# A change to a kernel

A Trainium2 kernel in raw Bass. Each change is traced through the code before it is run; then its result is given, and at the end why.

## The inputs

From the reference program:

~~~python
kernel_name = 'mk_adaln_d1_jaxref_r4_e2a5cf'
~~~

The reference program's inputs, by name, type and shape:

~~~text
L0_attn_hidden_states: float32 [4, 1024, 256]
L0_attn_Wq: float32 [1024, 256]
L0_attn_Wk: float32 [1024, 256]
L0_attn_Wv: float32 [1024, 256]
L0_attn_Wa: float32 [16, 256]
L0_attn_ba: float32 [16]
L0_attn_Wb: float32 [16, 256]
L0_attn_bb: float32 [16]
L0_attn_conv_q_w: float32 [1024, 1, 4]
L0_attn_conv_q_b: float32 [1024]
L0_attn_conv_k_w: float32 [1024, 1, 4]
L0_attn_conv_k_b: float32 [1024]
L0_attn_conv_v_w: float32 [1024, 1, 4]
L0_attn_conv_v_b: float32 [1024]
L0_attn_Wg: float32 [1024, 256]
L0_attn_bg: float32 [1024]
L0_attn_Wo: float32 [256, 1024]
L0_ffn_router_w: float32 [8, 256]
L0_ffn_w1: float32 [8, 512, 256]
L0_ffn_b1: float32 [8, 512]
L0_ffn_w2: float32 [8, 256, 512]
L0_ffn_b2: float32 [8, 256]
L0_c: float32 [4, 256]
L0_wmod: float32 [256, 1536]
~~~

## The kernel

This version passes the check below. Parts that the changes do not touch are left out, as marked.

~~~python
from contextlib import ExitStack
import concourse.bass as bass
from concourse import mybir
ALU = mybir.AluOpType
ACT = mybir.ActivationFunctionType
F32 = mybir.dt.float32
AX_X = mybir.AxisListType.X
P = 128
B, T, D = 4, 1024, 256
H, DH = 16, 64
C = H * DH
E, F = 8, 512
DC = D // P
M = C // P
FC = F // P
NT = T // P
G = 512
GH = T // G
GT = G // P
CLIP = 5.0
LN_EPS = 1e-5
# ... lines 22 to 28 stand in the diff
        def ps_in(stack):
            return lambda name, shape: stack.enter_context(nc.psum_tensor(name, shape, F32))
        def sem(name):
            return top.enter_context(nc.semaphore(name))
        sb = sb_in(top)
        ident = sb("ident", [P, P])
        ones2 = sb("ones2", [P, P])
# ... lines 36 to 52 stand in the diff
        experts(nc, sem, w1, b1, w2, h2T, comb, acc)
        finish(nc, sem, gates, x1, acc, out)
def modulation(nc, top, sem, cT, wmod, rw, ident_d, ones2_d, ident, ones2, modT, gates, rw_sb):
    s_load, s_silu, s_bc = sem("mod_loaded"), sem("mod_silu"), sem("mod_spread")
    s_col, s_row, s_v = sem("mod_columns"), sem("mod_rows"), sem("mod_vector")
    with ExitStack() as st:
        c_sb = st.enter_context(nc.sbuf_tensor("c_sb", [P, DC, B], F32))
        sc = st.enter_context(nc.sbuf_tensor("silu_c", [P, DC, B], F32))
        scb = st.enter_context(nc.sbuf_tensor("silu_c_spread", [P, DC, B, P], F32))
        wm = st.enter_context(nc.sbuf_tensor("wmod_sb", [P, DC, 6 * D], F32))
        absg = st.enter_context(nc.sbuf_tensor("gate_size", [P, 2 * B * D], F32))
        sgn = st.enter_context(nc.sbuf_tensor("gate_sign", [P, 2 * B * D], F32))
        raw = st.enter_context(nc.sbuf_tensor("gate_raw", [P, 2 * B * D], F32))
        ones = st.enter_context(nc.sbuf_tensor("ones_row", [P, P], F32))
        pm = st.enter_context(nc.psum_tensor("pm", [P, 12, B], F32))
        pg = st.enter_context(nc.psum_tensor("pg", [P, 2 * B, D], F32))
        block = st.enter_context(nc.Block())
        @block.sync
        def _(sp):
            sp.dma_start(c_sb[:], cT).then_inc(s_load, 16)
            sp.dma_start(wm[:], wmod).then_inc(s_load, 16)
            sp.dma_start(ident[:], ident_d).then_inc(s_load, 16)
            sp.dma_start(ones2[:], ones2_d).then_inc(s_load, 16)
            sp.dma_start(rw_sb[:], rw).then_inc(s_load, 16)
            sp.wait_ge(s_load, 80)
        @block.scalar
        def _(act):
            act.wait_ge(s_load, 80)
            nc.scalar.activation(sc[:], c_sb[:], ACT.Silu).then_inc(s_silu, 1)
# ... lines 82 to 138 left out
        block = st.enter_context(nc.Block())
        @block.sync
        def _(sp):
            for b in range(B):
                sp.dma_start(xs[:, b * NT:(b + 1) * NT, :], x[:, b * NT:(b + 1) * NT, :]).then_inc(s_x, 16)
        @block.scalar
        def _(act):
            act.wait_ge(s_ag, B * NT + 1)
            nc.scalar.activation(sd[:], mv[:, :, 1], ACT.Sqrt, bias=eps[:, 0:1]).then_inc(s_sq, 1)
# ... lines 148 to 181 left out
def gate_scalars(nc, sem, wab, bab, hT, ab_s):
    s_w, s_p, s_a, s_o = sem("ab_weights"), sem("ab_product"), sem("ab_sigmoid"), sem("ab_stored")
    with ExitStack() as st:
        w = st.enter_context(nc.sbuf_tensor("wab_sb", [P, DC, 2 * H], F32))
        bias = st.enter_context(nc.sbuf_tensor("bab_sb", [2 * H, 1], F32))
        ab = st.enter_context(nc.sbuf_tensor("ab", [2 * H, B, T], F32))
        pa = st.enter_context(nc.psum_tensor("pa", [P, 2, G], F32))
        block = st.enter_context(nc.Block())
        @block.sync
        def _(sp):
            sp.dma_start(w[:], wab).then_inc(s_w, 16)
            sp.dma_start(bias[:], bab).then_inc(s_w, 16)
            sp.wait_ge(s_a, B * GH)
            sp.dma_start(ab_s, ab[:]).then_inc(s_o, 16)
            sp.wait_ge(s_o, 16)
        @block.scalar
        def _(act):
            act.wait_ge(s_w, 32)
            for g in range(B * GH):
                act.wait_ge(s_p, g + 1)
                nc.scalar.activation(ab[:].rearrange("h b t -> h (b t)")[:, g * G:(g + 1) * G],
                                     pa[0:2 * H, g % 2, :], ACT.Sigmoid, bias=bias[:, 0:1]).then_inc(s_a, 1)
        @block.tensor
        def _(pe):
            pe.wait_ge(s_w, 32)
            for g in range(B * GH):
                if g >= 2:
                    pe.wait_ge(s_a, g - 1)
                for dc in range(DC):
# ... lines 211 to 216 stand in the diff
    s_k, s_o, s_z = sem("p_kn"), sem("p_stored"), sem("p_zero")
    s_r, s_tick, s_st = sem("p_recip"), sem("p_tick"), sem("p_unit_stored")
    with ExitStack() as st:
        w = st.enter_context(nc.sbuf_tensor("wqkv_sb", [P, 2, 3, DC, P], F32))
        cw = st.enter_context(nc.sbuf_tensor("convp_sb", [P, 2, 3, 5], F32))
        raw = st.enter_context(nc.sbuf_tensor("raw", [P, 4 + T], F32))
        tap = st.enter_context(nc.sbuf_tensor("tap", [P, T], F32))
        res = st.enter_context(nc.sbuf_tensor("res", [P, 3, T], F32))
        sq = st.enter_context(nc.sbuf_tensor("sq", [P, T], F32))
        tick2 = st.enter_context(nc.sbuf_tensor("p_tick2", [P, 8], F32))
        tick = st.enter_context(nc.sbuf_tensor("p_tick", [P, 8], F32))
        pp = st.enter_context(nc.psum_tensor("pp", [P, 2, T], F32))
        pn = st.enter_context(nc.psum_tensor("pn", [P, T], F32))
        block = st.enter_context(nc.Block())
        NB = M * B
        @block.gpsimd
        def _(pool):
            with pool.Fori(0, M) as m:
                pool.wait_ge(s_tap, 1 + m * (B * 3))
                pool.wait_ge(s_tick, 1 + m * (2 * B + 1))
                nc.gpsimd.tensor_tensor(tick[:], ones2[:, 0:8], ones2[:, 0:8], ALU.add).then_inc(s_tick, 1)
                pool.dma_start(w[:, 0], wqkv[bass.ds(m, 1)].rearrange("a p n c k -> (a p) n c k")).then_inc(s_w, 16)
                pool.dma_start(cw[:, 0], convp[bass.ds(m, 1)].rearrange("a p n k -> (a p) n k")).then_inc(s_w, 16)
                for b in range(B):
                    pool.wait_ge(s_silu, 1 + m * (3 * B) + 3 * (b + 1))
                    pool.wait_ge(s_k, 1 + m * B + (b + 1))
                    pool.wait_ge(s_tick, 1 + m * (2 * B + 1) + (2 * b + 1))
                    nc.gpsimd.tensor_tensor(tick[:], ones2[:, 0:8], ones2[:, 0:8], ALU.add).then_inc(s_tick, 1)
                    for n in range(3):
                        pool.dma_start(qkv_s[n, b, bass.ds(m, 1)].rearrange("a p t -> (a p) t"),
                                     res[:, n, :]).then_inc(s_o, 16)
# ... lines 248 to 253 left out
        def _(act):
# ... lines 255 to 343 left out
    s_ab, s_in, s_d, s_y, s_o = sem("s_ab"), sem("s_in"), sem("s_step"), sem("s_y"), sem("s_out")
# ... lines 345 to 347 left out
        S = st.enter_context(nc.sbuf_tensor("state", [P, HI, DH], F32))
        W = st.enter_context(nc.sbuf_tensor("outer", [P, HI, DH], F32))
        r = st.enter_context(nc.sbuf_tensor("seen", [P, HI], F32))
        u = st.enter_context(nc.sbuf_tensor("update", [P, HI], F32))
# ... lines 352 to 357 left out
        block = st.enter_context(nc.Block())
# ... lines 359 to 438 left out
    s_y = [sem("o_y_even"), sem("o_y_odd")]
    s_w, s_gp, s_g = sem("o_weights"), sem("o_gate_product"), sem("o_gate")
    s_m, s_op, s_t, s_x1 = sem("o_gated"), sem("o_product"), sem("o_scaled"), sem("o_x1")
# ... lines 442 to 447 left out
        tmp = st.enter_context(nc.sbuf_tensor("o_tmp", [P, 2, D], F32))
        pg = st.enter_context(nc.psum_tensor("o_pg", [P, 2, G], F32))
        po = st.enter_context(nc.psum_tensor("o_po", [P, 2, G], F32))
        block = st.enter_context(nc.Block())
# ... lines 452 to 464 left out
        def _(act):
            act.wait_ge(s_w, 64)
            for i in range(NG * M):
                act.wait_ge(s_gp, i + 1)
                if i >= 2:
                    act.wait_ge(s_m, i - 1)
                nc.scalar.activation(g_sb[:, i % 2, :], pg[:, i % 2, :], ACT.Silu,
                                     bias=bg_sb[:, i % M:i % M + 1]).then_inc(s_g, 1)
# ... lines 473 to 514 left out
    N = B * NT
    s_b, s_st, s_ag, s_sq = sem("n_loaded"), sem("n_stats"), sem("n_moments"), sem("n_root")
    s_n, s_t, s_e, s_l = sem("n_normed"), sem("n_turned"), sem("n_kept"), sem("n_logits")
    s_v, s_x, s_c, s_cc = sem("n_vector"), sem("n_exp"), sem("n_comb_turned"), sem("n_comb_kept")
    s_b2, s_a = sem("n_bias"), sem("n_acc")
# ... lines 520 to 537 left out
        block = st.enter_context(nc.Block())
        NG = B * GH
        def wide(ap):
            return ap.rearrange("p (n a) -> p n a", a=1).broadcast_to([P, N, E])
        @block.sync
        def _(sp):
            sp.dma_start(b2_sb[:], b2).then_inc(s_b, 16)
        @block.scalar
        def _(act):
            act.wait_ge(s_ag, N + 1)
            nc.scalar.activation(sd[:], mv[:, :, 1], ACT.Sqrt, bias=eps[:, 0:1]).then_inc(s_sq, 1)
            act.wait_ge(s_v, E + 11)
            nc.scalar.activation(ex[:, 1, :], ex[:, 0, :], ACT.Exp).then_inc(s_x, 1)
# ... lines 551 to 643 left out
    s_w = [sem("e_weights_even"), sem("e_weights_odd")]
    s_h, s_g, s_y, s_a = sem("e_up"), sem("e_gelu"), sem("e_down"), sem("e_acc")
# ... lines 646 to 651 left out
        py = st.enter_context(nc.psum_tensor("py", [P, 4, G], F32))
        block = st.enter_context(nc.Block())
        NG = B * GH
        @block.sync
        def _(sp):
            for e in range(E):
                if e >= 2:
                    sp.wait_ge(s_y, 1 + (e - 1) * NG * GT)
                sp.dma_start(w1_sb[:, e % 2], w1[e]).then_inc(s_w[e % 2], 16)
                sp.dma_start(w2_sb[:, e % 2], w2[e]).then_inc(s_w[e % 2], 16)
                sp.dma_start(b1_sb[:, e % 2], b1[e]).then_inc(s_w[e % 2], 16)
# ... lines 663 to 720 left out
def finish(nc, sem, gates, x1, acc, out):
    s_m, s_a, s_o = sem("f_scaled"), sem("f_sum"), sem("f_stored")
    with ExitStack() as st:
        block = st.enter_context(nc.Block())
        @block.sync
        def _(sp):
            for b in range(B):
                sp.wait_ge(s_a, (b + 1) * NT)
                sp.dma_start(out[:, b * NT:(b + 1) * NT, :], acc[:, b * NT:(b + 1) * NT, :]).then_inc(s_o, 16)
            sp.wait_ge(s_o, 16 * B)
        @block.vector
        def _(dve):
            for i in range(B * NT):
                nc.vector.tensor_tensor(acc[:, i, :], acc[:, i, :], gates[:, 1, i // NT, :], ALU.mult).then_inc(s_m, 1)
            for i in range(B * NT):
                dve.wait_ge(s_m, i + 1)
                nc.vector.tensor_tensor(acc[:, i, :], acc[:, i, :], x1[:, i, :], ALU.add).then_inc(s_a, 1)
def kernel(**inputs):
    import numpy as np
    import concourse.bacc as bacc
    from concourse.bass_utils import run_bass_kernel_spmd
    a = {k[3:]: np.asarray(v) for k, v in inputs.items()}
    def cols(w):
        return w.T.reshape(w.shape[1] // P, P, w.shape[0]).transpose(1, 0, 2)
    wqkv = np.stack([cols(a["attn_W" + n]).reshape(P, DC, M, P) for n in "qkv"])
    convp = np.stack([np.concatenate([a[f"attn_conv_{n}_w"].reshape(C, 4), a[f"attn_conv_{n}_b"].reshape(C, 1)], 1)
# ... lines 747 to 752 stand in the diff
        "cT": a["c"].T.reshape(DC, P, B).transpose(1, 0, 2),
        "wmod": a["wmod"].reshape(DC, P, 6 * D).transpose(1, 0, 2),
        "wqkv": wqkv.transpose(3, 1, 0, 2, 4),
        "convp": convp.transpose(1, 2, 0, 3),
        "wg": cols(a["attn_Wg"]),
        "bg": a["attn_bg"].reshape(M, P).T,
        "wab": cols(np.concatenate([a["attn_Wa"], a["attn_Wb"]], 0)),
        "bab": np.concatenate([a["attn_ba"], a["attn_bb"]]).reshape(2 * H, 1),
        "wo": cols(a["attn_Wo"]),
        "rw": cols(a["ffn_router_w"]),
        "w1": np.stack([cols(w) for w in a["ffn_w1"]]),
        "b1": a["ffn_b1"].reshape(E, FC, P).transpose(0, 2, 1),
        "w2": np.stack([cols(w) for w in a["ffn_w2"]]),
# ... lines 766 to 771 stand in the diff
    for name, v in arrays.items():
        v = np.ascontiguousarray(v)
        feeds[name + "_in"] = v
        args.append(nc.dram_tensor(name + "_in", v.shape, F32, kind="ExternalInput").ap())
    args.append(nc.dram_tensor("out_0", (P, B * NT, D), F32, kind="ExternalOutput").ap())
    args.append(nc.dram_tensor("qkv_scratch", (3, B, M, P, T), F32, kind="Internal").ap())
    args.append(nc.dram_tensor("ab_scratch", (2 * H, B, T), F32, kind="Internal").ap())
# ... lines 779 to 783 left out
~~~

## The check

Each version is built for the chip and then run in the instruction-level simulator with its race detector on. The run must end, and the outputs must be finite and agree with the reference within bounds. A version can fail by a data race, a semaphore race, a deadlock, NaN or inf, wrong values, a read of memory that it has not written, or a refusal by the build. The simulator fills memory that was never written with NaN and refuses most reads of bytes that still belong to an earlier tile.

## Change 1, to the kernel above

~~~diff
--- before.py
+++ after.py
@@ -22,7 +22,7 @@
 NORM_EPS = 1e-12
 SA, CA, GA, SB, CB, GB = range(6)
 def adaln_delta_moe(nc, x, cT, wmod, wqkv, convp, wg, bg, wab, bab, wo, rw, w1, b1, w2, b2,
-                    ident_d, ones2_d, out, qkv_s, ab_s, y_s):
+                    ident_d, ones2_d, tri_d, mask_d, bab_row, out, qkv_s, ab_s, y_s):
     with ExitStack() as top:
         def sb_in(stack):
             return lambda name, shape: stack.enter_context(nc.sbuf_tensor(name, shape, F32))
@@ -36,17 +36,25 @@
         modT = sb("modT", [P, 12, B])
         gates = sb("gates", [P, 2, B, D])
         rw_sb = sb("rw_sb", [P, DC, E])
+        modulation(nc, top, sem, cT, wmod, rw, ident_d, ones2_d, ident, ones2, modT, gates, rw_sb)
+        hT = sb("hT", [P, DC, B * T])
+        norm_first(nc, sem, x, ident, modT, hT)
+        gate_scalars(nc, sem, wab, bab, hT, ab_s)
+        with ExitStack() as st:
+            fmax = sb_in(st)("fmax", [P, 1])
+            flag = st.enter_context(nc.sbuf_tensor("flag", [P, 1], mybir.dt.int32))
+            with ExitStack() as st2:
+                la, bt = sb_in(st2)("log_alpha", [P, B * NT, H]), sb_in(st2)("beta_tok", [P, B * NT, H])
+                gate_logs(nc, sem, wab, bab_row, hT, la, bt)
+                delta_fast(nc, sem, ident, wqkv, convp, tri_d, mask_d, hT, la, bt, ab_s, y_s, fmax)
+            judge(nc, sem, fmax, flag)
+            clipped = nc.values_load(flag[0:1, 0:1], min_val=0, max_val=1)
+            with nc.If(clipped > 0):
+                project(nc, sem, wqkv, convp, ones2, hT, qkv_s)
+                scan(nc, sem, ones2, qkv_s, ab_s, y_s)
         x1 = sb("x1", [P, B * NT, D])
-        modulation(nc, top, sem, cT, wmod, rw, ident_d, ones2_d, ident, ones2, modT, gates, rw_sb)
-        with ExitStack() as attn:
-            asb = sb_in(attn)
-            hT = asb("hT", [P, DC, B * T])
-            norm_first(nc, sem, x, ident, modT, hT)
-            gate_scalars(nc, sem, wab, bab, hT, ab_s)
-            project(nc, sem, wqkv, convp, ones2, hT, qkv_s)
-            scan(nc, sem, ones2, qkv_s, ab_s, y_s)
-            attn_out(nc, sem, x, y_s, wg, bg, wo, hT, gates, x1)
-        h2T = sb("h2T", [P, DC, B * T])
+        attn_out(nc, sem, x, y_s, wg, bg, wo, hT, gates, x1)
+        h2T = hT
         comb = sb("comb", [P, B * NT, E])
         acc = sb("acc", [P, B * NT, D])
         norm_second(nc, sem, ident, modT, rw_sb, b2, x1, h2T, comb, acc)
@@ -211,6 +219,587 @@
                     last = nc.tensor.matmul(pa[0:2 * H, g % 2, :], w[:, dc, :], hT[:, dc, g * G:(g + 1) * G],
                                             start=(dc == 0), stop=(dc == DC - 1))
                 last.then_inc(s_p, 1)
+def gate_logs(nc, sem, wab, bab_row, hT, la, bt):
+    s_w, s_p, s_z, s_a, s_m = (sem("gl_weights"), sem("gl_product"), sem("gl_logits"), sem("gl_act"),
+                               sem("gl_mins"))
+    N = B * NT
+    with ExitStack() as st:
+        w = st.enter_context(nc.sbuf_tensor("gl_w", [P, DC, 2 * H], F32))
+        bias = st.enter_context(nc.sbuf_tensor("gl_bias", [P, 2 * H], F32))
+        z = st.enter_context(nc.sbuf_tensor("gl_z", [P, N, 2 * H], F32))
+        az = st.enter_context(nc.sbuf_tensor("gl_abs", [P, N, H], F32))
+        pz = st.enter_context(nc.psum_tensor("gl_pz", [P, N, 2 * H], F32))
+        block = st.enter_context(nc.Block())
+        @block.sync
+        def _(sp):
+            sp.dma_start(w[:], wab).then_inc(s_w, 16)
+            sp.dma_start(bias[:], bab_row.broadcast_to([P, 2 * H])).then_inc(s_w, 16)
+        @block.tensor
+        def _(pe):
+            pe.wait_ge(s_w, 32)
+            for i in range(N):
+                for dc in range(DC):
+                    last = nc.tensor.matmul(pz[:, i, :], hT[:, dc, i * P:(i + 1) * P], w[:, dc, :],
+                                            start=(dc == 0), stop=(dc == DC - 1))
+            last.then_inc(s_p, 1)
+        @block.vector
+        def _(dve):
+            dve.wait_ge(s_w, 32)
+            dve.wait_ge(s_p, 1)
+            brow = bias[:].rearrange("p (a h) -> p a h", a=1).broadcast_to([P, N // 2, 2 * H])
+            for i in range(2):
+                nc.vector.tensor_tensor(z[:, i * N // 2:(i + 1) * N // 2, :], pz[:, i * N // 2:(i + 1) * N // 2, :],
+                                        brow, ALU.add).then_inc(s_z, 1)
+            dve.wait_ge(s_z, 2)
+            nc.vector.tensor_scalar(la[:], z[:, :, 0:H], 0.0, None, ALU.min).then_inc(s_m, 1)
+            dve.wait_ge(s_a, 4)
+            dve.wait_ge(s_m, 1)
+            nc.vector.tensor_tensor(la[:], la[:], az[:], ALU.subtract).then_inc(s_m, 1)
+            dve.wait_ge(s_m, 2)
+        @block.scalar
+        def _(act):
+            act.wait_ge(s_z, 2)
+            nc.scalar.activation(bt[:], z[:, :, H:2 * H], ACT.Sigmoid).then_inc(s_a, 1)
+            nc.scalar.activation(az[:], z[:, :, 0:H], ACT.Abs).then_inc(s_a, 1)
+            act.wait_ge(s_a, 2)
+            nc.scalar.activation(az[:], az[:], ACT.Exp, scale=-1.0).then_inc(s_a, 1)
+            act.wait_ge(s_a, 3)
+            nc.scalar.activation(az[:], az[:], ACT.Ln, bias=1.0).then_inc(s_a, 1)
+TRI64, TRI32, AFTER64, CHUNK0, CHUNK1 = range(5)
+CH = 64
+HB = 32
+NCH = T // CH
+NN = 2 * NT * 2
+NG_K = 4
+LIMIT = 4.99
+def delta_fast(nc, sem, ident, wqkv, convp, tri_d, mask_d, hT, la, bt, ab_s, y_s, fmax):
+    (s_turn, s_c, s_w, s_ar) = (sem("d_turn"), sem("d_const"), sem("d_weights"), sem("d_alpha_rows"))
+    (s_proj, s_raw, s_tap, s_tp, s_silu) = (sem("d_proj"), sem("d_raw"), sem("d_taps"), sem("d_tap_part"),
+                                            sem("d_silu"))
+    (s_sel, s_lm, s_sm, s_pd, s_ex) = (sem("d_select"), sem("d_masked_logs"), sem("d_small_sums"), sem("d_log_sums"),
+                                       sem("d_exp"))
+    (s_kt, s_ktok, s_vt, s_v0, s_ksq) = (sem("d_k_turned"), sem("d_k_kept"), sem("d_v_turned"), sem("d_v0"),
+                                         sem("d_k_square"))
+    (s_n2, s_rt, s_sc, s_km) = (sem("d_norm2"), sem("d_norm"), sem("d_scalars"), sem("d_kmax"))
+    (s_em, s_ec, s_y0) = (sem("d_masked_decay"), sem("d_decay_c"), sem("d_y0_khat"))
+    (s_kk, s_T, s_kq, s_AT) = (sem("d_kk"), sem("d_T"), sem("d_kq"), sem("d_AT"))
+    (s_x0, s_tq, s_sub, s_xt) = (sem("d_x_one"), sem("d_T_turned"), sem("d_subst"), sem("d_X_turned"))
+    (s_p1, s_p1e, s_p2, s_p2e) = (sem("d_join1"), sem("d_join1_kept"), sem("d_join2"), sem("d_join2_kept"))
+    (s_yk, s_yke, s_g, s_q) = (sem("d_yk"), sem("d_yk_kept"), sem("d_gamma_rows"), sem("d_q_decayed"))
+    (s_U, s_Ue, s_S, s_Se, s_y, s_ye) = (sem("d_u"), sem("d_u_kept"), sem("d_s"), sem("d_s_kept"), sem("d_y"),
+                                         sem("d_y_kept"))
+    (s_ua, s_z, s_zt, s_m, s_r, s_end, s_o) = (sem("d_u_abs"), sem("d_z"), sem("d_z_turned"), sem("d_bound"),
+                                               sem("d_bound_max"), sem("d_end"), sem("d_stored"))
+    s_mx = sem("d_max")
+    TURNS = (B // 2) * M
+    U6 = [(n, b2) for n in (1, 0, 2) for b2 in range(2)]
+    with ExitStack() as st:
+        def sb(name, *shape):
+            return st.enter_context(nc.sbuf_tensor("d_" + name, [P, *shape], F32))
+        tri = sb("tri", 5, P)
+        msk = sb("msk", 2 * HB + CH)
+        mask_d32, mask_o32, mask_t64 = msk[:, 0:HB], msk[:, HB:2 * HB], msk[:, 2 * HB:]
+        w = sb("w", 3, DC, P)
+        cw = sb("cw", 3, 5)
+        raw = sb("raw", 2, 4 + T)
+        tap = sb("tap", 2, T)
+        qT, kT, vT = sb("qT", 2, T), sb("kT", 2, T), sb("vT", 2, T)
+        res = [qT, kT, vT]
+        yT = vT
+        lsu, bsu = sb("lsu", NN), sb("bsu", NN)
+        ktok = sb("ktok", NN, DH)
+        L = [sb("L0", NN, CH), sb("L1", NN, CH)]
+        R = [sb("R0", NN, DH), sb("R1", NN, DH)]
+        KG = [sb("KG0", NN, DH), sb("KG1", NN, DH)]
+        QA = [sb("QA0", NN, CH), sb("QA1", NN, CH)]
+        ksq = KG[0]
+        Lm_t = R[0]
+        Pp, Xn = sb("Pp", NN, HB), sb("Xn", NN, HB)
+        Lm_d, Lm_o = Pp, Xn
+        ex4 = sb("ex4", 4, NN)
+        Ed, Eo = sb("Ed", NN, HB), sb("Eo", NN, HB)
+        Y0 = tap[:].rearrange("p a (n c) -> p (a n) c", c=DH)
+        Z = KG
+        Ua = ktok
+        Td, To, Tq, X = sb("Td", NN, HB), sb("To", NN, HB), sb("Tq", HB, HB), sb("X", HB, HB)
+        tmp = Td
+        arow = sb("arow", 2, T)
+        grow = raw[:, :, 4:]
+        n2, rt, rn, brn, cc, yc = (sb("n2", NN), sb("rt", NN), sb("rn", NN), sb("brn", NN), sb("cc", NN),
+                                   sb("yc", NN))
+        kmax = sb("kmax", NN, NG_K)
+        zero = sb("zero", CH)
+        msc = tap
+        fm = sb("fm", 8)
+        fone = sb("fone", 1)
+        ps = st.enter_context(nc.psum_tensor("d_ps", [P, 8, G], F32))
+        SA_, SB_, SC_, SD_ = ps[:, 0:2], ps[:, 2:4], ps[:, 4:6], ps[:, 6:8]
+        def nview(pair, width):
+            return pair.rearrange("p a (n c) -> p (a n) c", c=width)
+        half = [slice(0, CH), slice(CH, P)]
+        def hview(pair):
+            return pair.rearrange("p h (t c) -> p t h c", c=CH)
+        def by_head(ap):
+            return ap.rearrange("p (t h) c -> p t h c", h=2)
+        def tile_heads(buf, rows, t8):
+            return buf[rows].rearrange("p (b t h) c -> p b t (h c)", b=2, h=2)[:, :, t8, :]
+        def wide(ap, n, width):
+            return ap.rearrange("p (n a) -> p n a", a=1).broadcast_to([ap.shape[0], n, width])
+        def mwide(ap, n):
+            return ap.rearrange("p (a c) -> p a c", a=1).broadcast_to([P, n, ap.shape[1]])
+        block = st.enter_context(nc.Block())
+        def turns(eng, body):
+            with eng.Fori(0, B // 2) as bp:
+                with eng.Fori(0, M) as m:
+                    body(bp, m, bp * M + m)
+        @block.sync
+        def _(sp):
+            sp.dma_start(tri[:], tri_d).then_inc(s_c, 16)
+            sp.dma_start(msk[:], mask_d).then_inc(s_c, 16)
+            sp.sem_inc(s_turn, 1)
+            for su in range(TURNS):
+                bp, m = su // M, su % M
+                sp.dma_start(w[:], wqkv[m]).then_inc(s_w, 16)
+                sp.dma_start(cw[:], convp[m]).then_inc(s_w, 16)
+                for b2 in range(2):
+                    for h in range(2):
+                        sp.dma_start(arow[h * DH:(h + 1) * DH, b2, :],
+                                     ab_s[2 * m + h, 2 * bp + b2:2 * bp + b2 + 1, :].broadcast_to([DH, T])
+                                     ).then_inc(s_ar, 16)
+                sp.wait_ge(s_ye, 4 * (su + 1))
+                for b2 in range(2):
+                    sp.dma_start(y_s[2 * bp + b2, m], yT[:, b2, :]).then_inc(s_o, 16)
+                sp.wait_ge(s_o, 32 * (su + 1))
+                sp.wait_ge(s_end, su + 1)
+                sp.sem_inc(s_turn, 1)
+        @block.scalar
+        def _(act):
+            def body(bp, m, su):
+                act.wait_ge(s_turn, su + 1)
+                act.wait_ge(s_w, su * 32 + 32)
+                def silu(i):
+                    n, b2 = U6[i]
+                    act.wait_ge(s_tap, su * 6 + (i + 1))
+                    nc.scalar.activation(res[n][:, b2, :], tap[:, i % 2, :], ACT.Silu).then_inc(s_silu, 1)
+                for i, (n, b2) in enumerate(U6):
+                    act.wait_ge(s_proj, su * 6 + (i + 1))
+                    if i >= 2:
+                        act.wait_ge(s_silu, su * 6 + (i - 1))
+                    pp = (SA_, SB_)[i % 2].rearrange("p a c -> p (a c)")
+                    nc.scalar.activation(raw[:, i % 2, 4:], pp, ACT.Identity)
+                    nc.scalar.activation(tap[:, i % 2, :], pp, ACT.Identity, bias=cw[:, n, 4:5],
+                                         scale=cw[:, n, 3:4]).then_inc(s_raw, 1)
+                    if i >= 1:
+                        silu(i - 1)
+                silu(5)
+                for b2, pair in enumerate((SC_, SD_)):
+                    act.wait_ge(s_kt, su * 2 + (b2 + 1))
+                    nc.scalar.activation(ktok[:, b2 * 16:(b2 + 1) * 16, :], nview(pair, DH),
+                                         ACT.Identity).then_inc(s_ktok, 1)
+                act.wait_ge(s_sm, su + 1)
+                nc.scalar.activation(ex4[:].rearrange("p a n -> p (a n)"), ps[:, 0, 0:4 * NN],
+                                     ACT.Exp).then_inc(s_ex, 1)
+                for i, (dst, pair) in enumerate(((Ed, SB_), (Eo, SC_))):
+                    act.wait_ge(s_pd, su * 4 + (i + 1))
+                    nc.scalar.activation(dst[:], nview(pair, HB), ACT.Exp).then_inc(s_ex, 1)
+                for b2, pair in enumerate((SD_, SA_)):
+                    act.wait_ge(s_pd, su * 4 + (b2 + 3))
+                    for cp in range(2):
+                        last = nc.scalar.activation(QA[cp][half[cp], b2 * 16:(b2 + 1) * 16, :],
+                                                    nview(pair, CH)[half[cp]], ACT.Exp)
+                    last.then_inc(s_ex, 1)
+                act.wait_ge(s_n2, su + 1)
+                nc.scalar.activation(rt[:], n2[:], ACT.Sqrt).then_inc(s_rt, 1)
+                act.wait_ge(s_p1, su + 1)
+                for cp in range(2):
+                    rows = slice(cp * CH, cp * CH + HB)
+                    last = nc.scalar.activation(Pp[rows], nview(SD_, HB)[rows], ACT.Identity)
+                last.then_inc(s_p1e, 1)
+                act.wait_ge(s_p2, su + 1)
+                for cp in range(2):
+                    rows = slice(cp * CH, cp * CH + HB)
+                    last = nc.scalar.activation(L[cp][rows, :, HB:CH], nview(SA_, HB)[rows], ACT.Identity,
+                                                scale=-1.0)
+                last.then_inc(s_p2e, 1)
+                for b2, pair in enumerate((SB_, SC_)):
+                    act.wait_ge(s_yk, su * 2 + (b2 + 1))
+                    for cp in range(2):
+                        last = nc.scalar.activation(L[cp][half[1 - cp], b2 * 16:(b2 + 1) * 16, :],
+                                                    nview(pair, CH)[half[1 - cp]], ACT.Identity)
+                    last.then_inc(s_yke, 1)
+                for hf in range(2):
+                    act.wait_ge(s_y, su * NCH + 8 * (hf + 1))
+                    for b2 in range(2):
+                        nc.scalar.activation(yT[:, b2, hf * G:(hf + 1) * G], ps[:, 2 * hf + b2, :],
+                                             ACT.Identity).then_inc(s_ye, 1)
+                act.wait_ge(s_Ue, su * NCH + NCH)
+                act.wait_ge(s_y0, su * 5 + 5)
+                act.wait_ge(s_km, su + 1)
+                for cp in range(2):
+                    last = nc.scalar.activation(Ua[half[cp]], R[cp][half[cp]], ACT.Abs)
+                last.then_inc(s_ua, 1)
+            turns(act, body)
+        @block.gpsimd
+        def _(pool):
+            def body(bp, m, su):
+                count = pool.compute_val(su + 1)
+                pool.wait_ge(s_c, 32)
+                pool.wait_ge(s_turn, count)
+                nc.gpsimd.memset(X[:], 0.0).then_inc(s_x0, 1)
+                count = pool.compute_val(su * 2 + 1)
+                pool.wait_ge(s_c, 32)
+                pool.wait_ge(s_x0, count)
+                nc.gpsimd.memset(X[:].rearrange("p r c -> p (r c)")[:, 0:HB * HB:HB + 1], 1.0).then_inc(s_x0, 1)
+                pool.wait_ge(s_sel, su * 2 + 2)
+                nc.gpsimd.tensor_tensor(Lm_d[:], wide(lsu[:], NN, HB), mwide(mask_d32, NN), ALU.mult)
+                nc.gpsimd.tensor_tensor(Lm_o[:], wide(lsu[:], NN, HB), mwide(mask_o32, NN), ALU.mult)
+                nc.gpsimd.tensor_tensor(Lm_t[:], wide(lsu[:], NN, CH), mwide(mask_t64, NN), ALU.mult).then_inc(s_lm, 1)
+                pool.wait_ge(s_ktok, su * 2 + 2)
+                nc.gpsimd.tensor_tensor(ksq[:], ktok[:], ktok[:], ALU.mult).then_inc(s_ksq, 1)
+                pool.wait_ge(s_ex, su * 5 + 5)
+                nc.gpsimd.tensor_tensor(Ed[:], Ed[:], mwide(mask_d32, NN), ALU.mult).then_inc(s_em, 1)
+                for cp in range(2):
+                    pool.wait_ge(s_em, su * 3 + (cp + 1))
+                    nc.gpsimd.tensor_tensor(QA[cp][half[cp]], QA[cp][half[cp]], mwide(mask_t64, NN)[half[cp]],
+                                            ALU.mult).then_inc(s_em, 1)
+                pool.wait_ge(s_em, su * 3 + 3)
+                pool.wait_ge(s_n2, su + 1)
+                for cp in range(2):
+                    if cp:
+                        pool.wait_ge(s_y0, su * 5 + 2)
+                    nc.gpsimd.tensor_tensor(KG[cp][half[cp]], ktok[half[cp]], wide(ex4[half[cp], 1, :], NN, DH),
+                                            ALU.mult).then_inc(s_y0, 1)
+                    pool.wait_ge(s_y0, su * 5 + (2 * cp + 1))
+                    rows = half[1 - cp]
+                    nc.gpsimd.tensor_tensor(KG[cp][rows], wide(ex4[rows, 2 + cp, :], NN, DH),
+                                            mwide(ident[:, rows], NN)[rows], ALU.mult).then_inc(s_y0, 1)
+                pool.wait_ge(s_y0, su * 5 + 4)
+                pool.wait_ge(s_sc, su * 5 + 5)
+                nc.gpsimd.tensor_tensor(Y0, ktok[:], wide(yc[:], NN, DH), ALU.mult).then_inc(s_y0, 1)
+                pool.wait_ge(s_ua, su + 1)
+                pool.wait_ge(s_km, su + 1)
+                for g in range(NG_K):
+                    if g >= 2:
+                        pool.wait_ge(s_zt, su * 2 * NG_K + 2 * (g - 1))
+                    nc.gpsimd.tensor_tensor(Z[g % 2][:], Ua[:], wide(kmax[:, :, g], NN, DH), ALU.mult).then_inc(s_z, 1)
+            turns(pool, body)
+        @block.vector
+        def _(dve):
+            dve.wait_ge(s_c, 32)
+            nc.vector.memset(raw[:, :, 0:4], 0.0).then_inc(s_mx, 1)
+            nc.vector.memset(zero[:], 0.0).then_inc(s_mx, 1)
+            nc.vector.memset(L[0][HB:CH, :, 0:HB], 0.0).then_inc(s_mx, 1)
+            nc.vector.memset(L[1][CH + HB:P, :, 0:HB], 0.0).then_inc(s_mx, 1)
+            nc.vector.memset(fmax[:], 0.0).then_inc(s_mx, 1)
+            dve.wait_ge(s_mx, 5)
+            def body(bp, m, su):
+                dve.wait_ge(s_turn, su + 1)
+                for dst, src in ((lsu, la), (bsu, bt)):
+                    nc.vector.tensor_scalar(dst[:].rearrange("p (n h) -> p n h", h=2),
+                                            src[:, bass.ds(bp * 16, 16), bass.ds(m * 2, 2)], 1.0, None,
+                                            ALU.mult).then_inc(s_sel, 1)
+                dve.wait_ge(s_w, su * 32 + 32)
+                for i, (n, b2) in enumerate(U6):
+                    dve.wait_ge(s_raw, su * 6 + (i + 1))
+                    for j, k in enumerate((2, 1, 0)):
+                        ins = nc.vector.scalar_tensor_tensor(
+                            out=tap[:, i % 2, :], in0=raw[:, i % 2, 1 + k:1 + k + T], scalar=cw[:, n, k:k + 1],
+                            in1=tap[:, i % 2, :], op0=ALU.mult, op1=ALU.add)
+                        if j < 2:
+                            ins.then_inc(s_tp, 1)
+                            dve.wait_ge(s_tp, su * 12 + (2 * i + j + 1))
+                    ins.then_inc(s_tap, 1)
+                dve.wait_ge(s_ar, su * 64 + 64)
+                dve.wait_ge(s_tap, su * 6 + 6)
+                for b2 in range(2):
+                    for c in range(NCH):
+                        ins = nc.vector.tensor_tensor_scan(grow[:, b2, c * CH:(c + 1) * CH],
+                                                           arow[:, b2, c * CH:(c + 1) * CH], zero[:], 1.0,
+                                                           ALU.mult, ALU.add)
+                ins.then_inc(s_g, 1)
+                dve.wait_ge(s_ktok, su * 2 + 2)
+                nc.vector.tensor_reduce(kmax[:].rearrange("p n g -> p (n g)"),
+                                        ktok[:].rearrange("p n (g c) -> p (n g) c", g=NG_K), AX_X, ALU.max,
+                                        apply_absolute_value=True).then_inc(s_km, 1)
+                dve.wait_ge(s_ksq, su + 1)
+                nc.vector.tensor_reduce(n2[:], ksq[:], AX_X,
+                                        ALU.add).then_inc(s_n2, 1)
+                dve.wait_ge(s_rt, su + 1)
+                nc.vector.tensor_scalar(rn[:], rt[:], NORM_EPS, None, ALU.max).then_inc(s_sc, 1)
+                dve.wait_ge(s_sc, su * 5 + 1)
+                nc.vector.reciprocal(rn[:], rn[:]).then_inc(s_sc, 1)
+                dve.wait_ge(s_sc, su * 5 + 2)
+                nc.vector.tensor_tensor(brn[:], bsu[:], rn[:], ALU.mult).then_inc(s_sc, 1)
+                dve.wait_ge(s_sc, su * 5 + 3)
+                nc.vector.tensor_tensor(cc[:], brn[:], rn[:], ALU.mult).then_inc(s_sc, 1)
+                dve.wait_ge(s_sc, su * 5 + 4)
+                dve.wait_ge(s_ex, su * 5 + 1)
+                nc.vector.scalar_tensor_tensor(out=yc[:], in0=cc[:], scalar=-1.0, in1=ex4[:, 0, :], op0=ALU.mult,
+                                               op1=ALU.mult).then_inc(s_sc, 1)
+                dve.wait_ge(s_em, su * 3 + 1)
+                nc.vector.tensor_tensor(Ed[:], Ed[:], wide(cc[:], NN, HB), ALU.mult).then_inc(s_ec, 1)
+                nc.vector.tensor_tensor(Eo[:], Eo[:], wide(cc[:], NN, HB), ALU.mult).then_inc(s_ec, 1)
+                for b2, pair in enumerate((SB_, SC_)):
+                    dve.wait_ge(s_vt, su * 2 + (b2 + 1))
+                    ns = slice(b2 * 16, (b2 + 1) * 16)
+                    for cp in range(2):
+                        ins = nc.vector.tensor_tensor(R[cp][half[cp], ns, :], nview(pair, DH)[half[cp]],
+                                                      wide(brn[half[cp], ns], 16, DH), ALU.mult)
+                    ins = nc.vector.memset(R[0][half[1], b2 * 16:b2 * 16 + 2, :], 0.0)
+                    ins.then_inc(s_v0, 1)
+                dve.wait_ge(s_ec, su * 2 + 2)
+                for b2, pair in enumerate((SD_, SA_)):
+                    dve.wait_ge(s_kk, su * 2 + (b2 + 1))
+                    ns = slice(b2 * 16, (b2 + 1) * 16)
+                    for q4 in range(4):
+                        rows = slice(q4 * HB, (q4 + 1) * HB)
+                        c0 = (q4 % 2) * HB
+                        ins = nc.vector.tensor_tensor(by_head(Td[rows, ns, :]), hview(pair)[rows, :, :, c0:c0 + HB],
+                                                      by_head(Ed[rows, ns, :]), ALU.mult)
+                        if q4 % 2:
+                            ins = nc.vector.tensor_tensor(by_head(To[rows, ns, :]), hview(pair)[rows, :, :, 0:HB],
+                                                          by_head(Eo[rows, ns, :]), ALU.mult)
+                    ins.then_inc(s_T, 1)
+                dve.wait_ge(s_T, su * 2 + 2)
+                nc.vector.transpose(Tq[:], Td[:].rearrange("p n s -> p s n")).then_inc(s_tq, 1)
+                dve.wait_ge(s_em, su * 3 + 3)
+                for b2, pair in enumerate((SB_, SC_)):
+                    dve.wait_ge(s_kq, su * 2 + (b2 + 1))
+                    ns = slice(b2 * 16, (b2 + 1) * 16)
+                    for cp in range(2):
+                        a = by_head(QA[cp][half[cp], ns, :])
+                        ins = nc.vector.tensor_tensor(a, hview(pair)[half[cp]], a, ALU.mult)
+                    ins.then_inc(s_AT, 1)
+                dve.wait_ge(s_g, su + 1)
+                for cp in range(2):
+                    for h in range(2):
+                        for b2 in range(2):
+                            ins = nc.vector.tensor_tensor(
+                                QA[cp][half[1 - cp], b2 * 16 + h:(b2 + 1) * 16:2, :],
+                                qT[half[h], b2, :].rearrange("p (t a c) -> p t a c", a=2, c=CH)[:, :, cp, :],
+                                grow[half[h], b2, :].rearrange("p (t a c) -> p t a c", a=2, c=CH)[:, :, cp, :],
+                                ALU.mult)
+                ins.then_inc(s_q, 1)
+                dve.wait_ge(s_x0, su * 2 + 2)
+                dve.wait_ge(s_tq, su + 1)
+                for s in range(HB - 1):
+                    left, known = HB - 1 - s, s + 1
+                    if s:
+                        dve.wait_ge(s_sub, su * 62 + 2 * s)
+                    tv = tmp[:].rearrange("p a b -> p (a b)")[:, 0:left * known].rearrange("p (r c) -> p r c", c=known)
+                    nc.vector.tensor_tensor(
+                        tv, Tq[:, s, s + 1:].rearrange("p (r a) -> p r a", a=1).broadcast_to([P, left, known]),
+                        X[:, s, 0:known].rearrange("p (a c) -> p a c", a=1).broadcast_to([P, left, known]),
+                        ALU.mult).then_inc(s_sub, 1)
+                    dve.wait_ge(s_sub, su * 62 + (2 * s + 1))
+                    nc.vector.tensor_tensor(X[:, s + 1:, 0:known], X[:, s + 1:, 0:known], tv,
+                                            ALU.subtract).then_inc(s_sub, 1)
+                dve.wait_ge(s_sub, su * 62 + 62)
+                for q4 in range(4):
+                    rows = slice(q4 * HB, (q4 + 1) * HB)
+                    c0 = (q4 % 2) * HB
+                    nc.vector.transpose(L[q4 // 2][rows, :, c0:c0 + HB].rearrange("p n r -> p r n"), X[rows])
+                nc.vector.transpose(Xn[:].rearrange("p n c -> p c n"),
+                                    X[:].rearrange("p r c -> p c r")).then_inc(s_xt, 1)
+                for c in range(NCH):
+                    t8, cp = c // 2, c % 2
+                    rows = half[cp]
+                    dve.wait_ge(s_U, su * NCH + (c + 1))
+                    nc.vector.tensor_copy(tile_heads(R[cp], rows, t8),
+                                          ps[rows, 6, 0:4 * DH].rearrange("p (b c) -> p b c", b=2)
+                                          ).then_inc(s_Ue, 1)
+                    if c < NCH - 1:
+                        dve.wait_ge(s_S, su * (NCH - 1) + (c + 1))
+                        nc.vector.tensor_copy(tile_heads(R[1 - cp], rows, (c + 1) // 2),
+                                              ps[rows, 7, 0:4 * DH].rearrange("p (b c) -> p b c", b=2)
+                                              ).then_inc(s_Se, 1)
+                for i in range(2 * NG_K):
+                    g, b2 = i // 2, i % 2
+                    pair = (SC_, SD_)[i % 2]
+                    dve.wait_ge(s_zt, su * 2 * NG_K + (i + 1))
+                    if i >= 2:
+                        dve.wait_ge(s_r, su * 2 * NG_K + (i - 1))
+                    for hf in range(2):
+                        hs = slice(hf * G, (hf + 1) * G)
+                        nc.vector.tensor_tensor_scan(
+                            msc[:, i % 2, hs], arow[:, b2, hs], pair[:, hf, :],
+                            0.0 if hf == 0 else msc[:, i % 2, G - 1:G], ALU.mult, ALU.add).then_inc(s_m, 1)
+                        dve.wait_ge(s_m, su * 4 * NG_K + (2 * i + hf + 1))
+                    nc.vector.tensor_reduce(fm[:, i:i + 1], msc[:, i % 2, :], AX_X, ALU.max).then_inc(s_r, 1)
+                dve.wait_ge(s_r, su * 2 * NG_K + 2 * NG_K)
+                nc.vector.tensor_reduce(fone[:], fm[:], AX_X, ALU.max).then_inc(s_mx, 1)
+                dve.wait_ge(s_mx, su * 1 + 6)
+                nc.vector.tensor_tensor(fmax[:], fmax[:], fone[:], ALU.max).then_inc(s_end, 1)
+            turns(dve, body)
+            dve.wait_ge(s_end, TURNS)
+        @block.tensor
+        def _(pe):
+            pe.wait_ge(s_c, 32)
+            def body(bp, m, su):
+                pe.wait_ge(s_turn, su + 1)
+                pe.wait_ge(s_w, su * 32 + 32)
+                for i, (n, b2) in enumerate(U6):
+                    if i >= 2:
+                        pe.wait_ge(s_raw, su * 6 + (i - 1))
+                    pair = (SA_, SB_)[i % 2]
+                    for g in range(GH):
+                        for dc in range(DC):
+                            last = nc.tensor.matmul(pair[:, g, :], w[:, n, dc, :],
+                                                    hT[:, dc, bass.ds(bp * (2 * T) + (b2 * T + g * G), G)],
+                                                    start=(dc == 0), stop=(dc == DC - 1))
+                    last.then_inc(s_proj, 1)
+                for b2, pair in enumerate((SC_, SD_)):
+                    pe.wait_ge(s_silu, su * 6 + (b2 + 1))
+                    for t8 in range(NT):
+                        last = nc.tensor.transpose(nview(pair, P)[:, t8, :], kT[:, b2, t8 * P:(t8 + 1) * P],
+                                                   ident[:])
+                    last.then_inc(s_kt, 1)
+                pe.wait_ge(s_lm, su + 1)
+                pe.wait_ge(s_raw, su * 6 + 6)
+                for i, c in enumerate((TRI64, AFTER64, CHUNK0, CHUNK1)):
+                    last = nc.tensor.matmul(ps[:, 0, i * NN:(i + 1) * NN], tri[:, c, :], lsu[:], start=True,
+                                            stop=True)
+                last.then_inc(s_sm, 1)
+                for a in range(2):
+                    last = nc.tensor.matmul(SB_[:, a, :], tri[:, TRI32, :],
+                                            Lm_d[:].rearrange("p n c -> p (n c)")[:, a * G:(a + 1) * G],
+                                            start=True, stop=True)
+                last.then_inc(s_pd, 1)
+                pe.wait_ge(s_ktok, su * 2 + 2)
+                for a in range(2):
+                    last = nc.tensor.matmul(SC_[:, a, :], tri[:, TRI64, :],
+                                            Lm_o[:].rearrange("p n c -> p (n c)")[:, a * G:(a + 1) * G],
+                                            start=True, stop=True)
+                last.then_inc(s_pd, 1)
+                pe.wait_ge(s_ex, su * 5 + 1)
+                for b2, pair in enumerate((SD_, SA_)):
+                    for a in range(2):
+                        last = nc.tensor.matmul(pair[:, a, :], tri[:, AFTER64, :],
+                                                Lm_t[:, b2 * 16 + 8 * a:b2 * 16 + 8 * (a + 1), :]
+                                            .rearrange("p n c -> p (n c)"),
+                                                start=True, stop=True)
+                    last.then_inc(s_pd, 1)
+                for b2, pair in enumerate((SB_, SC_)):
+                    pe.wait_ge(s_silu, su * 6 + (5 + b2))
+                    pe.wait_ge(s_ex, su * 5 + (2 + b2))
+                    for t8 in range(NT):
+                        last = nc.tensor.transpose(nview(pair, P)[:, t8, :], vT[:, b2, t8 * P:(t8 + 1) * P],
+                                                   ident[:])
+                    last.then_inc(s_vt, 1)
+                for other, order, s_done in ((kT, (SD_, SA_), s_kk), (qT, (SB_, SC_), s_kq)):
+                    for b2, pair in enumerate(order):
+                        freed, kept = (s_ex, su * 5 + (4 + b2)) if other is kT else (s_v0, su * 2 + (b2 + 1))
+                        count = pe.compute_val(kept)
+                        pe.wait_ge(s_c, 32)
+                        pe.wait_ge(freed, count)
+                        for t8 in range(NT):
+                            for h in range(2):
+                                for cp in range(2):
+                                    c = 2 * t8 + cp
+                                    hr, cr = slice(h * DH, (h + 1) * DH), slice(cp * CH, (cp + 1) * CH)
+                                    last = nc.tensor.matmul(hview(pair)[cr, t8, h, :],
+                                                            kT[hr, b2, c * CH:(c + 1) * CH],
+                                                            other[hr, b2, c * CH:(c + 1) * CH],
+                                                            start=True, stop=True)
+                        last.then_inc(s_done, 1)
+                count = pe.compute_val(su + 1)
+                count1 = pe.compute_val(su * 2 + 2)
+                pe.wait_ge(s_c, 32)
+                pe.wait_ge(s_xt, count)
+                pe.wait_ge(s_T, count1)
+                for n in range(NN):
+                    for cp in range(2):
+                        lo, hi = slice(cp * CH, cp * CH + HB), slice(cp * CH + HB, (cp + 1) * CH)
+                        last = nc.tensor.matmul(nview(SD_, HB)[lo, n, :], To[hi, n, :], L[cp][hi, n, HB:CH],
+                                                start=True, stop=True)
+                last.then_inc(s_p1, 1)
+                count = pe.compute_val(su + 1)
+                pe.wait_ge(s_c, 32)
+                pe.wait_ge(s_p1e, count)
+                for n in range(NN):
+                    for cp in range(2):
+                        lo = slice(cp * CH, cp * CH + HB)
+                        last = nc.tensor.matmul(nview(SA_, HB)[lo, n, :], Xn[lo, n, :], Pp[lo, n, :],
+                                                start=True, stop=True)
+                last.then_inc(s_p2, 1)
+                count = pe.compute_val(su + 1)
+                count1 = pe.compute_val(su * 5 + 5)
+                pe.wait_ge(s_c, 32)
+                pe.wait_ge(s_p2e, count)
+                pe.wait_ge(s_y0, count1)
+                for b2, pair in enumerate((SB_, SC_)):
+                    count = pe.compute_val(su * 2 + (b2 + 1))
+                    pe.wait_ge(s_c, 32)
+                    pe.wait_ge(s_AT, count)
+                    for n in range(b2 * 16, (b2 + 1) * 16):
+                        for cp in range(2):
+                            last = nc.tensor.matmul(nview(pair, CH)[half[1 - cp], n % 16, :], Y0[half[cp], n, :],
+                                                    L[cp][half[cp], n, :], start=True, stop=True)
+                    last.then_inc(s_yk, 1)
+                pe.wait_ge(s_yke, su * 2 + 2)
+                pe.wait_ge(s_v0, su * 2 + 2)
+                pe.wait_ge(s_q, su + 1)
+                def heads(c):
+                    for b2 in range(2):
+                        for h in range(2):
+                            yield b2, h, b2 * 16 + (c // 2) * 2 + h
+                def y_of(c, which):
+                    for b2, h, n in heads(c):
+                        if b2 == which:
+                            last = nc.tensor.matmul(ps[half[h], 2 * (c // 8) + b2, (c % 8) * CH:(c % 8 + 1) * CH],
+                                                    R[c % 2][:, n, :], QA[c % 2][:, n, :], start=True, stop=True)
+                    if which == 1:
+                        last.then_inc(s_y, 1)
+                for c in range(NCH):
+                    cp = c % 2
+                    if c:
+                        pe.wait_ge(s_Se, su * (NCH - 1) + c)
+                    for b2, h, n in heads(c):
+                        last = nc.tensor.matmul(ps[half[cp], 6, (2 * b2 + h) * DH:(2 * b2 + h + 1) * DH],
+                                                L[cp][:, n, :], R[cp][:, n, :], start=True, stop=True)
+                    last.then_inc(s_U, 1)
+                    if c:
+                        y_of(c - 1, 0)
+                    pe.wait_ge(s_Ue, su * NCH + (c + 1))
+                    if c < NCH - 1:
+                        for b2, h, n in heads(c):
+                            last = nc.tensor.matmul(ps[half[cp], 7, (2 * b2 + h) * DH:(2 * b2 + h + 1) * DH],
+                                                    KG[cp][:, n, :], R[cp][:, n, :], start=True, stop=True)
+                        last.then_inc(s_S, 1)
+                    if c:
+                        y_of(c - 1, 1)
+                y_of(NCH - 1, 0)
+                y_of(NCH - 1, 1)
+                for i in range(2 * NG_K):
+                    g, b2 = i // 2, i % 2
+                    pe.wait_ge(s_z, su * NG_K + (g + 1))
+                    if i >= 2:
+                        pe.wait_ge(s_m, su * 4 * NG_K + 2 * (i - 1))
+                    for t8 in range(NT):
+                        last = nc.tensor.transpose(nview((SC_, SD_)[i % 2], P)[:, t8, :], Z[g % 2][:, b2 * 16 + 2 * t8:b2 * 16 + 2 * t8 + 2, :]
+                                                   .rearrange("p h c -> p (h c)"),
+                                                   ident[:])
+                    last.then_inc(s_zt, 1)
+            turns(pe, body)
+def judge(nc, sem, fmax, flag):
+    s_v, s_g = sem("j_vector"), sem("j_all")
+    with ExitStack() as st:
+        ok = st.enter_context(nc.sbuf_tensor("j_ok", [P, 1], F32))
+        bad = st.enter_context(nc.sbuf_tensor("j_bad", [P, 1], F32))
+        bad_all = st.enter_context(nc.sbuf_tensor("j_bad_all", [P, 1], F32))
+        block = st.enter_context(nc.Block())
+        @block.vector
+        def _(dve):
+            nc.vector.tensor_scalar(ok[:], fmax[:], LIMIT, None, ALU.is_lt).then_inc(s_v, 1)
+            dve.wait_ge(s_v, 1)
+            nc.vector.tensor_scalar(bad[:], ok[:], 0.5, None, ALU.is_lt).then_inc(s_v, 1)
+            dve.wait_ge(s_g, 1)
+            nc.vector.tensor_copy(flag[:], bad_all[:]).then_inc(s_v, 1)
+            dve.wait_ge(s_v, 3)
+        @block.gpsimd
+        def _(pool):
+            pool.wait_ge(s_v, 2)
+            nc.gpsimd.partition_all_reduce(bad_all[:], bad[:], P, bass.bass_isa.ReduceOp.max).then_inc(s_g, 1)
 def project(nc, sem, wqkv, convp, ones2, hT, qkv_s):
     s_w, s_p, s_raw, s_tap = sem("p_weights"), sem("p_product"), sem("p_raw"), sem("p_taps")
     s_silu, s_sq, s_nn, s_rt = sem("p_silu"), sem("p_square"), sem("p_norm2"), sem("p_norm")
@@ -747,6 +1336,12 @@
                       .reshape(M, P, 5) for n in "qkv"])
     ident = np.eye(P, dtype=np.float32)
     ones2 = np.kron(np.eye(2, dtype=np.float32), np.ones((DH, DH), np.float32))
+    r, c = np.arange(P)[:, None], np.arange(P)[None, :]
+    same64, same32 = r // CH == c // CH, r // HB == c // HB
+    tri = np.stack([same64 & (r <= c), same32 & (r <= c), same64 & (r > c), (r // CH == 0) & (c >= 0),
+                    (r // CH == 1) & (c >= 0)], 1).astype(np.float32)
+    c32, c64 = np.arange(HB)[None, :], np.arange(CH)[None, :]
+    mask = np.concatenate([r % HB > c32, (r % HB > c32) | (r // HB % 2 == 1), r % CH <= c64], 1).astype(np.float32)
     tiles = lambda z: z.reshape(B * NT, P, D).transpose(1, 0, 2)
     arrays = {
         "x": tiles(a["attn_hidden_states"]),
@@ -766,6 +1361,9 @@
         "b2": a["ffn_b2"],
         "ident": ident,
         "ones2": ones2,
+        "tri": tri,
+        "mask": mask,
+        "babr": np.concatenate([a["attn_ba"], a["attn_bb"]]).reshape(1, 2 * H),
     }
     nc = bacc.Bacc("TRN2", target_bir_lowering=False, num_devices=1)
     feeds, args = {}, []
~~~

### Trace

1. Hunks in order.
- `adaln_delta_moe`: new arguments `tri_d, mask_d, bab_row`. `hT` becomes a top buffer, `h2T = hT`, and `x1` is allocated later. `project` and `scan` sit under `nc.If(clipped > 0)`.
- `gate_logs`: `gl_*` buffers, PSUM `gl_pz` (2 banks), 5 semaphores.
- `delta_fast`: 16 turns, all 8 PSUM banks as pairs SA_ (0-1), SB_ (2-3), SC_ (4-5), SD_ (6-7), many aliased buffers, about 56 semaphores.
- `judge`: `fmax` to `flag`.
- Host: `tri`, `mask`, `babr` appended after `ones2`.

2. Space, in bytes per partition. Top: `hT` 32768, `gates` 8192, `ident` and `ones2` 1024, `modT` 192, `rw_sb` 64, `fmax` and `flag` 8, `la` and `bt` 4096: 46344. `delta_fast`: `tri` 2560, `msk` 512, `w` 3072, `cw` 60, `raw` 8224, `tap` 8192, q/k/v 24576, `lsu`/`bsu` 256, `ktok` 8192, L, R, KG, QA 65536, `Pp`/`Xn` 8192, `ex4` 512, `Ed`/`Eo` 8192, Td/To/Tq/X 16384, `arow` 8192, six vectors 768, `kmax` 512, `zero` 256, `fm`/`fone` 36: 164224. The total is 210568. The Trainium skill gives about 208 KiB usable, 212992, so 2424 remain for alignment and small constants. It fits, narrowly. PSUM: `d_ps` is exactly 16 KiB, and the PSUM tensors of the printed earlier stages sit on stacks that have closed.

3. Host arrays. `tri` stacks five [128,128] masks on axis 1: [P,5,P]. `mask` has 32+32+64 = 128 columns, equal to `2 * HB + CH`. `babr` is [1,32], and `bab_row.broadcast_to([P, 2 * H])` matches `gl_bias`. The order after `ones2` matches the signature.

4. `gate_logs`. `gl_pz` is 32×32 fp32, two banks; each half of 16 tiles is one bank. `la` = min(z,0) − ln(1+exp(−|z|)). ACT counts s_a 1..4 with waits at 2 and 3 between dependent steps; DVE waits for 4 and for `s_m` 1 before subtracting. Closed.

5. Turn boundaries. SP gives `s_turn` 1, then one more per turn after `s_ye` 4(su+1), `s_o` 32(su+1) and `s_end` su+1. Can an engine still be working at `s_end`? DVE's last step needs every scan; scans need `s_zt`, transposes need `s_z`, and Pool needs `s_ua`, which is ACT's last. So all five are finished. Turn 0, 7 and 15 loads of `w`, `cw`, `arow` follow that point; `su * 32 + 32` and `su * 64 + 64` ask for the full count of DMAs, none of a later turn in flight.

6. Convolution. For i=2, ACT waits `s_silu` su*6+1, so slot 0 of `raw` and `tap` is free; PE waits `s_raw` su*6+1 before rewriting SA_. For i=5, the waits are 4 and 4. `s_tp` rises 2 per i, 12 per turn. The tap k read begins at 1+k and the data at 4, so k=3 is the current token, supplied by ACT's scaled write. Columns 0:4 are zeroed once, and `grow = raw[:, :, 4:]` leaves them alone. Closed.

7. PSUM reuse before substitution. `s_sm` writes bank 0 after `s_raw` 6. `s_pd` 1 uses SB_ after `s_raw` 6; `s_pd` 2 uses SC_ after `s_ktok` 2; `s_pd` 3 and 4 use SD_ and SA_ after `s_ktok` 2 and `s_ex` 1. V turns use SB_, SC_ after `s_ex` 2 and 3. kk uses SD_, SA_ after `s_ex` 4 and 5; kq uses SB_, SC_ after `s_v0` 1 and 2. Every new writer waits for the reader of the old contents.

8. Row tiles. kk for h=0 and h=1 uses different row groups. Do they share a bank and quadrant, which the Trainium skill's PSUM page warns against? `hview` is `"p h (t c) -> p t h c"`, so h selects the bank: no. p1 has row tiles 32 and 96 writing quadrants 0 and 2; p2 has 0 and 64 writing 0 and 2; yk crosses to the opposite half. U, S and y contract all 128 rows. Closed.

9. Aliases. `Lm_t = R[0]`: DVE writes R after `s_vt`, which follows PE's Lm_t reads in MATMUL order. `Lm_o = Xn`: DVE's turn is after `s_em` 3, itself after `s_ex` 5. `Lm_d = Pp`: ACT writes after `s_p1`. `ksq = KG[0]`: Pool waits `s_n2`. `Y0` in `tap`: Pool has `s_ex` 5, after silu(5). `yT = vT`: vT was already turned. `Ua = ktok`: ACT waits `s_y0` 5 and `s_km`. `Z = KG`: Pool waits `s_ua`, which follows `s_Ue` 16, `s_U` 16 and so S(14). `msc = tap`: after `s_U`, hence after yk. `tmp = Td`: after `s_tq`.

10. Is `bsu` safe for DVE's own read, with no direct wait on `s_sel`? Pool waits `s_sel` 2 before the Lm products and then raises `s_ksq`; DVE waits `s_ksq`. Ordered.

11. Substitution. X's diagonal stride 33 covers 0..1023. s=0: known 1, left 31; s=15: 16×16 = 256 elements; s=30: left 1. `s_sub` ends at 62. The 32×32 block turns place T as Tq[n, s, r], then X back as L[c, n, r]. Is every L byte written? L[0] rows 32:64, columns 0:32 and L[1] rows 96:128, columns 0:32 are zeroed; diagonals come from DVE; the upper block from `s_p2e`; opposite halves from `s_yke`. Complete, and −D⁻¹BA⁻¹ comes out with the right orientation and sign.

12. c=0: state R[0][64:128] heads 0,1 of tile 0 of each batch were zeroed; S(0) goes to R[1][0:64], tile 0. c=1 writes R[0][64:128], tile 1. c=14 writes R[1], tile 7; c=15 writes none, so 15 `s_Se` counts match `NCH - 1`. The y writes use banks 0,1 for c<8 and 2,3 after; ACT reads banks 0,1 after `s_y` 8, when y_of(7,1) is done and later y goes elsewhere. Bank 6 for U is rewritten only after `s_Se` c, which follows DVE's copy of U(c-1).

13. Bound loop. `s_m` gains 16 a turn, `s_r` 8, `s_zt` 8, `s_z` 4, matching the multipliers. i=2 needs `s_m` 2, both scans of i=0. Z slot 0 at g=2 needs `s_zt` 2, both batches of g=0. `s_mx` begins at 5 and is awaited at su+6.

14. Cycles? DVE waits `s_rt`; ACT reaches it after QA exponentials, which need PE, Pool's `s_lm` and DVE's `s_sel` and `s_tap`, raised before that wait. Pool's `s_n2` needs `s_ksq`, raised earlier. PE's `s_y0` 5 needs `s_sc` 5, earlier on DVE than `s_xt`. No cycle.

15. DVE operand pairs in SBUF: `qT[half[h]]` with `grow[half[h]]`, and the others, start in one quadrant. Pool touches no PSUM. PSUM writes come from PE alone. `judge` uses Pool for the cross-partition maximum, and each step has a wait; the flag copy is complete before the block ends.

16. Values. The decays that ACT writes to `ex4`, `Ed`, `Eo` and `QA` are exp of sums of non-positive logs, so no overflow. T and Y0 carry cc, R carries β·rn, and T, QA and Y0 carry the inclusive decay, consistently; the bound compares with 4.99 and falls back to the old path. Reference lines and hidden `scan` lines are left out, so its exact formula cannot be compared.

17. Weighing. No fault has been found. The riskiest access is Pool's overwrite of KG by `Z`, closed by `pool.wait_ge(s_ua, su + 1)`. Remaining doubts are the 2424-byte margin and the runtime branch around whole blocks. The forecast is a pass.

Verdict before the run: it passes the check (chance of passing: 77 in 100).

### Result

The version failed with a data race.

~~~text
RaceCondition: Single-core race (core 0)
WRITE(x1) without proper synchronization with prior op READ(flag) which is Activation_sequencer instruction #1177, but this WRITE is only synchronized with Activation_sequencer instructions through #1175. The current op is SDMA packets on HWDGE queue of SP (qSPDynamicHW) engines 0,1,2,3,4,5,6,7,8,9,10,11,12,13,14,15 (#147 on engine 0).
Prior Instruction I-2686 : ACT TensorLoad out=[R[Activation_tmp_load_flag_2684]] in=[dt.int32@flag_set:[[1, 1], [1, 1]]] 
Current Instruction I-3691 :  SP DMACopy out=[dt.float32@x1_set:[[8192, 128], [1, 8192]]] in=[dt.float32@x_in_set:[[8192, 128], [1, 8192]]] queue=qSPDynamicHW mode=Copy oob_is_err=True cce_op=AluOpType.bypass single_packet=False ant_dge_precooked=True  update:S[o_weights]+=16
~~~

## Trying a fix

The message names a WRITE(x1), the SP copy I-3691 that loads `x` into `x1` and adds 16 to `o_weights`, against READ(flag), ACT's TensorLoad I-2686, which is Activation_sequencer instruction #1177. The write is ordered only after ACT through #1175. `values_load` makes that read after `judge` has closed its block. The change puts `fmax` and `flag` on `st`, which closes before `x1 = sb("x1", [P, B * NT, D])`, so `x1` takes their bytes just past `hT`. Closing this stack, which holds no block of its own, waits for no engine. With the branch untaken, the blocks of `project` and `scan` order nothing either, so SP can start its copy while ACT has yet to load. A repair must order every engine's load before reuse or keep the bytes apart. Keeping both tensors on `top` covers all loads and costs 8 bytes.

~~~diff
--- before.py
+++ after.py
@@ -42,6 +42,6 @@
         gate_scalars(nc, sem, wab, bab, hT, ab_s)
         with ExitStack() as st:
-            fmax = sb_in(st)("fmax", [P, 1])
-            flag = st.enter_context(nc.sbuf_tensor("flag", [P, 1], mybir.dt.int32))
+            fmax = sb("fmax", [P, 1])
+            flag = top.enter_context(nc.sbuf_tensor("flag", [P, 1], mybir.dt.int32))
             with ExitStack() as st2:
                 la, bt = sb_in(st2)("log_alpha", [P, B * NT, H]), sb_in(st2)("beta_tok", [P, B * NT, H])
~~~

`flag` now keeps its own bytes to the end, so neither the copy into `x1` nor any later tensor can overwrite it before an engine has loaded it. The total inside `delta_fast` stays at 210568 bytes, because both tensors were live there already; `attn_out` and the stages after it grow by 8 bytes plus any padding. No wait or count changes. The risk left is a fault that the race hid, in the left-out part of `attn_out` or in the final values. A pass is likely. Chance of passing: 85 in 100.

The patched version passed the check.

The pass confirms that keeping `fmax` and `flag` on `top` removes the reported overlap; the patched version was not run on a chip. The result does not say whether the branch was taken. The patch cures the fault and adds no wait. It gives up only the reuse of these bytes. The message names only `flag`; no run tested moving `flag` alone.

## Why change 1 failed

The deciding rule is in the Trainium skill's overview: engines run in parallel, and unsynchronized access to the same memory is a real hazard. Closing `st`, which holds no block of its own, frees the bytes of `fmax` and `flag` but stops no engine. Before the change there was no `flag`, and `x1` was allocated on `top` ahead of every stage, so its bytes were shared with nothing.

The order matters to the result: if the DMA landed first, ACT would branch on x data.

The trace in hindsight. Steps 1 and 2 held the facts and no later step used them. Step 1 noted that `x1` is allocated later; step 2 summed `fmax` and `flag` under "Top", although `with ExitStack() as st:` owned them. It left open that their bytes come free.

Step 9 went through aliases only inside `delta_fast`. Step 15 closed `flag` on its writer, the copy inside `judge`, and never asked who reads it afterwards. Step 17 named a doubt over "the runtime branch around whole blocks" but did not test it. The patched version leaves that branch as it was and changes only who owns the two tensors.

Step 5 has a slip without effect: the loads of turn 0 follow no earlier `s_end`, since no turn comes before them. The byte totals in step 2 recount correctly; only the ownership of `fmax`, `flag`, `la` and `bt` was wrong.

To carry over. Where a buffer's bytes are freed and allocated again, find every engine that reads the buffer, register loads for a branch included, and check that a wait or a barrier orders each of those reads before the first write to the new buffer.
